# A change to a kernel

A Trainium2 kernel in raw Bass. Each change is traced through the code before it is run; then its result is given, and at the end why.

## The inputs

The reference program's inputs, by name, type and shape:

~~~text
x: float32 [12500, 160]
src: int32 [212500]
dst: int32 [212500]
edge_attr_3: float32 [212500, 3]
edge_attr_4: float32 [212500, 4]
edge_attr_64: float32 [212500, 64]
node_vec1: float32 [12500, 1]
L0_gnn_ln1_w0: float32 [64]
L0_gnn_ln1_b0: float32 [64]
L0_gnn_ln1_w1: float32 [32]
L0_gnn_ln2_w0: float32 [64]
L0_gnn_ln2_b0: float32 [64]
L0_gnn_ln2_w1: float32 [32]
L0_gnn_msrc_ws: float32 [64, 64]
L0_gnn_msrc_wv: float32 [32, 32]
L0_gnn_mdst_ws: float32 [64, 64]
L0_gnn_mdst_bs: float32 [64]
L0_gnn_mdst_wv: float32 [32, 32]
L0_gnn_rw1: float32 [64, 64]
L0_gnn_rb1: float32 [64]
L0_gnn_rg1: float32 [64]
L0_gnn_rbe1: float32 [64]
L0_gnn_rw2: float32 [64, 64]
L0_gnn_rb2: float32 [64]
L0_gnn_rg2: float32 [64]
L0_gnn_rbe2: float32 [64]
L0_gnn_rw3: float32 [64, 224]
L0_gnn_roff: float32 [224]
L0_gnn_lin_ws: float32 [96, 128]
L0_gnn_lin_bs: float32 [128]
L0_gnn_lin_wv: float32 [128, 32]
L0_gnn_alpha_dot: float32 [8, 8]
L0_gnn_proj_ws: float32 [64, 64]
L0_gnn_proj_bs: float32 [64]
L0_gnn_proj_wv: float32 [32, 32]
L0_gnn_f1_ws: float32 [64, 192]
L0_gnn_f1_bs: float32 [192]
L0_gnn_f1_wv: float32 [32, 64]
L0_gnn_f2_ws: float32 [128, 64]
L0_gnn_f2_bs: float32 [64]
L0_gnn_f2_wv: float32 [64, 32]
L1_gnn_lin1_ws: float32 [64, 64]
L1_gnn_lin1_wv: float32 [32, 32]
L1_gnn_fc_w1: float32 [64, 64]
L1_gnn_fc_w2: float32 [64, 224]
L1_gnn_sc_ws: float32 [64, 96]
L1_gnn_sc_wv: float32 [32, 32]
L1_gnn_lin2_ws: float32 [96, 96]
L1_gnn_lin2_wv: float32 [128, 32]
~~~

## The kernel

This version passes the check below. Parts that the changes do not touch are left out, as marked.

~~~python
from contextlib import ExitStack
import numpy as np
import concourse.bass as bass
from concourse import mybir
F32 = mybir.dt.float32
I32 = mybir.dt.int32
BF16 = mybir.dt.bfloat16
ALU = mybir.AluOpType
ACT = mybir.ActivationFunctionType
AX = mybir.AxisListType
P = 128
Q = 32
NODES, EDGES = 12500, 212500
S, V, D = 64, 32, 3
VD = V * D
FEAT = S + VD
# ... lines 17 to 20 left out
UNIT = 4
# ... lines 22 to 26 left out
NB = 7
# ... lines 28 to 44 left out
AGG_A, AGG_B = S + VD + V + P, 2 * P
AGG = AGG_A + AGG_B
CONV_PLANES = (1, 2, 0, 1)
PLANE_AT = (3, 1, 2)
def bc(ap, axis, n):
    a = ap.unsqueeze(axis)
    shape = list(a.shape)
    shape[axis] = n
# ... lines 53 to 58 left out
    def sb(self, name, shape, dt=F32):
        return self.ctx.enter_context(self.nc.sbuf_tensor(f"{self.tag}_{name}", shape, dt))
# ... lines 61 to 68 left out
class Chain:
    def __init__(self, engine, sem, turn=0, per=0):
        self.engine, self.sem, self.base, self.n, self.per = engine, sem, turn * per, 0, per
    def link(self, ins):
        self.n += 1
        ins.then_inc(self.sem, 1)
        self.engine.wait_ge(self.sem, self.base + self.n)
    def close(self):
        assert self.n == self.per, (self.n, self.per)
def hold(engine, passed, *waits):
    for s, value in waits:
        engine.wait_ge(s, value)
    engine.sem_inc(passed, 1)
def load_kron(eng, done, dst, row, col, w):
    k, m = w.shape
    for d in range(D):
        eng.dma_start(dst[row + d:row + D * k:D, col + d:col + D * m:D], w,
                      allow_slow_non_contiguous=True).then_inc(done, 16)
    return D * 16
def load_planes(eng, done, dst, col, w, planes):
    k, m = w.shape
    for n, d in enumerate(planes):
        eng.dma_start(dst[d:D * k:D, col + n * m:col + n * m + m], w).then_inc(done, 16)
# ... lines 92 to 98 left out
def phase_steps(nc, tag, tiles, cols, cover, dst_first, dst_last, step_tile, step_block, step_base):
    with ExitStack() as ctx:
# ... lines 101 to 116 left out
        loaded, numbered, counted, table_done, stored = (
            a.sem(n) for n in ("loaded", "numbered", "counted", "table_done", "stored"))
        with nc.Block() as block:
            @block.sync
            def _(sp):
                sp.dma_start(di[:, 0, :], spread(dst_first)).then_inc(loaded, 16)
                sp.dma_start(di[:, 1, :], spread(dst_last)).then_inc(loaded, 16)
                sp.wait_ge(table_done, 1)
                for n, where in enumerate((step_tile, step_block)):
                    sp.dma_start(where.rearrange("(c p) -> p c", p=P), ti[:, n, :],
                                 allow_slow_non_contiguous=True).then_inc(stored, 16)
                sp.dma_start(step_base.rearrange("(c p) -> p c", p=P), tf[:, 2, :],
                             allow_slow_non_contiguous=True).then_inc(stored, 16)
# ... lines 130 to 134 left out
            def _(dve):
# ... lines 136 to 138 left out
                dve.wait_ge(loaded, 32)
# ... lines 140 to 177 left out
    return s.activation(stat, log, ACT.Exp, scale=-0.5)
# ... lines 179 to 187 left out
        cols = slice(b % 4 * P, b % 4 * P + P)
        t.transpose(banks[0:VD, 2 + b // 4, cols], src[:, b, S:FEAT], ident[:, :])
        last = t.transpose(banks[0:S, b // 4, cols], src[:, b, 0:S], ident[:, :])
    return last
def turned(banks, rows, first):
    for n, cols in enumerate((4 * P, (NB - 4) * P)):
        yield banks[0:rows, first + n, 0:cols], slice(n * 4 * P, n * 4 * P + cols)
def make_identity(nc, pool, ident, cleared, ready):
    nc.gpsimd.memset(ident[:, :], 0.0).then_inc(cleared, 1)
# ... lines 197 to 199 left out
def phase_nodes_in(nc, x, w, src_table, dst_feat):
    with ExitStack() as ctx:
        a = Arena(nc, ctx, "nin")
        banks = a.banks()
        ident = a.sb("ident", [P, P])
        w_s = a.sb("w_s", [S, 2 * S])
        w_v = a.sb("w_v", [VD, 2 * VD])
        bias = a.sb("bias", [P, S])
        g_s, b_s = a.sb("g_s", [S, 1]), a.sb("b_s", [S, 1])
        g_v = a.sb("g_v", [VD, 1])
        xb = a.sb("xb", [P, NB, FEAT])
        cs = a.sb("cs", [P, NB, FEAT])
        sq = a.sb("sq", [P, NB, FEAT])
# ... lines 213 to 219 left out
        (cleared, ident_ready, zeroed, weights, x_ready, summed, rooted, normed, turned_pe, turned_sb, mapped,
         dst_kept, src_kept, stored, dve_chain, act_chain, sp_passed) = (a.sem(n) for n in (
             "cleared", "ident_ready", "zeroed", "weights", "x_ready", "summed", "rooted", "normed", "turned_pe",
             "turned_sb", "mapped", "dst_kept", "src_kept", "stored", "dve_chain", "act_chain", "sp_passed"))
        xr = x.rearrange("(i j p) f -> i p j f", j=NB, p=P)
        tr = src_table.rearrange("(i j p) f -> i p j f", j=NB, p=P)
        with nc.Block() as block:
# ... lines 227 to 231 left out
            def _(sp):
# ... lines 233 to 237 left out
                for d in range(D):
                    sp.dma_start(g_v[d:VD:D, :], col_of(w["ln1_w1"])).then_inc(weights, 16)
# ... lines 240 to 244 left out
                with sp.Fori(0, NODE_ITERS) as i:
                    sp.dma_start(xb[:, :, :], xr[i]).then_inc(x_ready, 16)
# ... lines 247 to 250 left out
            def _(dve):
                v = nc.vector
                v.memset(dst_feat[:, BLOCKS, :], 0.0)
                with dve.Fori(0, NODE_ITERS) as i:
                    c = Chain(dve, dve_chain, i, 5)
                    dve.wait_ge(x_ready, 16 * i + 16)
                    eq_norm_sums(v, c, xb, mu, cs, sq, stat).then_inc(summed, 1)
                    c.close()
                    dve.wait_ge(rooted, i + 1)
                    eq_norm_apply(v, c, xb, cs, stat, xn).then_inc(normed, 1)
# ... lines 261 to 269 left out
            def _(act):
                s = nc.scalar
                s.preload_act_table_set(TABLES)
                with act.Fori(0, NODE_ITERS) as i:
                    c = Chain(act, act_chain, i, 1)
                    act.wait_ge(summed, i + 1)
                    inverse_root(s, c, stat[:, :, :], log[:, :, :]).then_inc(rooted, 1)
# ... lines 277 to 281 left out
                    last.then_inc(turned_sb, 1)
# ... lines 283 to 289 left out
            def _(pe):
# ... lines 291 to 293 left out
                with pe.Fori(0, NODE_ITERS) as i:
                    pe.wait_ge(normed, i + 1)
                    turn_features(t, banks, xn, ident).then_inc(turned_pe, 1)
                    pe.wait_ge(turned_sb, i + 1)
# ... lines 298 to 303 left out
def phase_edges(nc, attention, x_table, esT, src_dst, geometry, step_tile, step_block, step_base, w,
                dst_feat=None, messages=None, keyed=None, sums=None):
    g_cols = D if attention else D + 1
    ls = 2 * S if attention else S + V
# ... lines 308 to 313 left out
    with ExitStack() as ctx:
        a = Arena(nc, ctx, "att" if attention else "conv")
        banks = a.banks()
        BX, BV, BM, BW, BT, BL = 0, 1, 2, 3, 4, 6
        ident, number = a.sb("ident", [P, P]), a.sb("number", [P, P])
# ... lines 319 to 333 left out
        sq, rs, xn, z, e = (a.sb(n, [P, UNIT * P]) for n in ("sq", "rs", "xn", "z", "e"))
# ... lines 335 to 363 left out
        (cleared, ident_ready, zeroed, weights, prepared, tables, prep_chain, es_landed, x_done, v_done, sq_done,
# ... lines 365 to 367 left out
         ea_done, u2_done, r2_done, sl_done, ad_done, post_done, agg_done, acc_done, first_ready, sp_passed, pool_passed) = (sem[n] for n in names)
# ... lines 369 to 377 left out
        with nc.Block() as block:
            @block.sync
            def _(sp):
                def load(dst, source, slow=False):
                    sp.dma_start(dst, source, allow_slow_non_contiguous=slow).then_inc(weights, 16)
# ... lines 383 to 448 left out
                with sp.Fori(0, ITERS) as i:
                    for h in range(2):
# ... lines 451 to 453 left out
                        load_half(k, h, wait_idx, lambda: hold(sp, sp_passed, (prod_done, k - 1)))
# ... lines 455 to 496 left out
            def _(pe):
# ... lines 498 to 505 left out
                def net_var(j, n):
                    pe.wait_ge(sq_done, layers * j + n + 1)
                    t.matmul(banks[:, BV, :], mean[:, :], sq[:, :], start=True, stop=True).then_inc(v_done, 1)
# ... lines 509 to 549 left out
                def linear(k):
                    pe.wait_ge(bev_done, 3 * k + 3)
                    for u in range(UNIT):
# ... lines 553 to 555 left out
                        if attention:
                            t.matmul(out[:, OUT_S:OUT_V], ones3[:, :], bias3[:, 1, 0:ls], start=False, stop=False,
                                     skip_group_check=True)
                        t.matmul(out[:, OUT_S:OUT_V + VD], chT[:, 1, cols], w_b[:, :], start=False, stop=False,
                                 skip_group_check=True)
                        last = t.matmul(out[:, OUT_V:OUT_V + VD], chT[0:VD, 2, cols], w_c[:, :], start=False, stop=True,
                                        skip_group_check=True)
# ... lines 563 to 605 left out
            def _(act):
                s = nc.scalar
                s.preload_act_table_set(TABLES)
                def square(j, n):
                    act.wait_ge(x_done, layers * j + n + 1)
                    s.activation(sq[:, :], banks[:, BX, :], ACT.Square, bias=net_cols[:, n, 0:1]).then_inc(sq_done, 1)
                def inverse_deviation(j, n):
                    act.wait_ge(v_done, layers * j + n + 1)
                    s.activation(rs[:, :], banks[:, BV, :], ACT.Ln, bias=net_cols[:, n, 3:4]).then_inc(log_done, 1)
                    act.wait_ge(log_done, layers * j + n + 1)
                    s.activation(rs[:, :], rs[:, :], ACT.Exp, scale=-0.5).then_inc(rs_done, 1)
                def sigmoid(j, n, between=lambda pair: None):
# ... lines 618 to 623 left out
                    s.activation(e[:, :], z[:, :] if norms else banks[:, BX, :], ACT.Exp, scale=-1.0).then_inc(e_done, 1)
                    between(0)
                    act.wait_ge(e_done, count)
                    s.activation(e[:, :], e[:, :], ACT.Ln, bias=1.0).then_inc(u_done, 1)
                    between(1)
                    act.wait_ge(u_done, count)
                    s.activation(e[:, :], e[:, :], ACT.Exp, scale=-1.0).then_inc(r_done, 1)
                def onehot_out(k, h):
                    act.wait_ge(ohT_done, k + 1)
                    s.activation(onehotT[:, :], banks[:, BT, :], ACT.Copy).then_inc(oht_done, 1)
                    act.wait_ge(glen_done, k + 1)
                    s.activation(glog[:, :], glen[h][:, :], ACT.Ln).then_inc(glog_done, 1)
                    act.wait_ge(glog_done, k + 1)
                    s.activation(glen[h][:, :], glog[:, :], ACT.Exp, scale=-0.5).then_inc(gr_done, 1)
# ... lines 638 to 645 left out
                def channels_out(k):
                    for c, rows in enumerate((P, P, VD)):
                        act.wait_ge(bt_done, 3 * k + c + 1)
                        s.activation(chT[0:rows, c, :], banks[0:rows, BT + c % 2, :], ACT.Copy).then_inc(bev_done, 1)
                def scalars_out(k, h, i):
# ... lines 651 to 653 left out
                    for pair in range(2):
                        bank = banks[:, BL + pair, :].rearrange("p (u c) -> p u c", u=2)
                        us = slice(2 * pair, 2 * pair + 2)
                        if attention:
                            s.activation(ea[:, us, :], bank[:, :, OUT_S:OUT_S + S], ACT.Exp, scale=-1.0).then_inc(ea_done, 1)
# ... lines 659 to 662 left out
                    if attention:
                        act.wait_ge(ea_done, 2 * k + 2)
                        s.activation(ea[:, :, :], ea[:, :, :], ACT.Ln, bias=1.0).then_inc(u2_done, 1)
                        act.wait_ge(u2_done, k + 1)
                        s.activation(ea[:, :, :], ea[:, :, :], ACT.Exp, scale=-1.0).then_inc(r2_done, 1)
# ... lines 668 to 698 left out
            def _(dve):
# ... lines 700 to 729 left out
                else:
# ... lines 731 to 734 left out
                    f_s, f_v = 0.25 * float(S + V) ** -0.5, 0.25 * float(4 * V) ** -0.5
# ... lines 736 to 860 left out
                def accumulate(k):
                    bs = [dve.value_load(blocks_sb[0:1, bass.ds(UNIT * k + u, 1)], min_val=0, max_val=BLOCKS)
                          for u in range(UNIT)]
                    for u in range(UNIT):
                        if u % 2 == 0:
                            dve.wait_ge(agg_done, 2 * k + u // 2 + 1)
                        at = sums[:, bass.ds(bs[u], 1), :].rearrange("p a f -> p (a f)")
# ... lines 868 to 913 left out
def phase_softmax(nc, keyed):
    L = STEPS
    with ExitStack() as ctx:
        a = Arena(nc, ctx, "smax")
        banks = a.banks()
        ident = a.sb("ident", [P, P])
# ... lines 920 to 928 left out
        (cleared, ident_ready, edge_set, loaded, chain, ends_ready, ends_turned, carried, enter_turned, shifted,
         exped, stored) = (a.sem(n) for n in (
             "cleared", "ident_ready", "edge_set", "loaded", "chain", "ends_ready", "ends_turned", "carried",
             "enter_turned", "shifted", "exped", "stored"))
        rows = keyed.rearrange("(q l) f -> q l f", l=L)
        with nc.Block() as block:
# ... lines 935 to 939 left out
            def _(sp):
                sp.dma_start(kd[:, :, :], rows).then_inc(loaded, 16)
                sp.wait_ge(edge_set, 1)
                sp.dma_start(keyx[1:P, 0:1], rows[0:P - 1, L - 1, HEADS:KEYED],
                             allow_slow_non_contiguous=True).then_inc(loaded, 16)
                sp.dma_start(keyx[0:P - 1, L + 1:L + 2], rows[1:P, 0, HEADS:KEYED],
                             allow_slow_non_contiguous=True).then_inc(loaded, 16)
                sp.wait_ge(exped, 1)
                sp.dma_start(rows, kd[:, :, :]).then_inc(stored, 16)
                sp.wait_ge(stored, 16)
            @block.vector
            def _(dve):
                v = nc.vector
                c = Chain(dve, chain)
                dve.wait_ge(loaded, 48)
# ... lines 955 to 957 left out
                for turn in range(2):
                    lo = turn
# ... lines 960 to 984 left out
            def _(pe):
                t = nc.tensor
                pe.wait_ge(ident_ready, 1)
                for turn in range(2):
# ... lines 989 to 994 left out
                    t.transpose(banks[:, 1, 0:HEADS], enters, ident[0:HEADS, 0:HEADS]).then_inc(enter_turned, 1)
            @block.scalar
            def _(act):
                nc.scalar.preload_act_table_set(TABLES)
                act.wait_ge(shifted, 1)
                nc.scalar.activation(kd[:, :, 0:HEADS], kd[:, :, 0:HEADS], ACT.Exp).then_inc(exped, 1)
def phase_attend(nc, messages, keyed, step_block, step_base, sums):
    BANK = 3
    with ExitStack() as ctx:
        a = Arena(nc, ctx, "attend")
        banks = a.banks()
# ... lines 1006 to 1013 left out
        (tables, numbered, rel_done, oh_done, wm_done, agg_done, acc_done, sp_passed) = (a.sem(n) for n in (
# ... lines 1015 to 1017 left out
        with nc.Block() as block:
# ... lines 1019 to 1071 left out
            def _(dve):
# ... lines 1073 to 1083 left out
                def accumulate(j, h):
                    dve.wait_ge(agg_done, j + 1)
                    for u in range(ITER):
                        b = dve.value_load(blocks_sb[0:1, bass.ds(ITER * j + u, 1)], min_val=0, max_val=BLOCKS)
                        at = sums[:, bass.ds(b, 1), :].rearrange("p a f -> p (a f)")
# ... lines 1089 to 1103 left out
def phase_nodes_mid(nc, x, attr, w, w1, sums, x_mid, src_table):
    F1 = 2 * P + S
    F1S, F1V = P + S, S * D
    W = 29
    with ExitStack() as ctx:
        a = Arena(nc, ctx, "mid")
        banks = a.banks()
        ident = a.sb("ident", [P, P])
# ... lines 1112 to 1115 left out
        g_s, b_s, g_v = a.sb("g_s", [S, 1]), a.sb("b_s", [S, 1]), a.sb("g_v", [VD, 1])
        attr_sb = a.sb("attr_sb", [P, BLOCKS])
        at = a.sb("at", [P, NB])
        xb, cs, xn, x1, out = (a.sb(n, [P, NB, FEAT]) for n in ("xb", "cs", "xn", "x1", "out"))
        ff, eb = a.sb("ff", [P, NB, F1S + F1V]), a.sb("eb", [P, NB, F1S])
# ... lines 1121 to 1128 left out
        xr, xo, tr = (q.rearrange("(i j p) f -> i p j f", j=NB, p=P) for q in (x, x_mid, src_table))
# ... lines 1130 to 1136 left out
        with nc.Block() as block:
# ... lines 1138 to 1144 left out
            def _(sp):
                done = q("weights")
                n = 0
                for dst, src in ((proj_s[:, :], w["proj_ws"]), (proj_b[:, :], spread(w["proj_bs"])),
# ... lines 1149 to 1152 left out
                    sp.dma_start(dst, src).then_inc(done, 16)
                    n += 16
                for d in range(D):
                    sp.dma_start(g_v[d:VD:D, :], col_of(w["ln2_w1"])).then_inc(done, 16)
# ... lines 1157 to 1163 left out
                sp.wait_ge(done, n)
                assert n == 16 * W
                with sp.Fori(0, NODE_ITERS) as i:
                    sp.dma_start(xb[:, :, :], xr[i]).then_inc(q("x_ready"), 16)
# ... lines 1168 to 1173 left out
            def _(dve):
                v = nc.vector
                dve.wait_ge(q("weights"), 16 * W)
                v.tensor_scalar(l1_s[:, :], l1_s[:, :], float(S) ** -0.5, None, ALU.mult)
                v.tensor_scalar(l1_v[:, :], l1_v[:, :], float(V) ** -0.5, None, ALU.mult)
                with dve.Fori(0, NODE_ITERS) as i:
# ... lines 1180 to 1196 left out
                    eq_norm_sums(v, c, x1, mu, cs, out, stat).then_inc(q("summed"), 1)
                    wait(dve, "rooted", i)
                    eq_norm_apply(v, c, x1, cs, stat, xn).then_inc(q("normed"), 1)
# ... lines 1200 to 1205 left out
                    v.tensor_tensor(ff[:, :, 0:F1S], ff[:, :, 0:F1S], bc(at[:, :], 2, F1S), ALU.mult).then_inc(q("ffs_done"), 1)
                    wait(dve, "exped", i)
                    c.link(v.tensor_scalar(eb[:, :, :], eb[:, :, :], 1.0, None, ALU.add))
                    c.link(v.reciprocal(eb[:, :, :], eb[:, :, :]))
                    v.tensor_tensor(ff[:, :, 0:P], ff[:, :, 0:P], eb[:, :, 0:P], ALU.mult)
                    for b in range(NB):
                        fv = ff[:, b, F1S:].rearrange("p (c d) -> p c d", d=D)
                        last = v.tensor_tensor(fv, fv, bc(eb[:, b, P:F1S], 2, D), ALU.mult)
                    last.then_inc(q("gated"), 1)
                    wait(dve, "mapped2", i)
                    for bank, b, n in groups(6):
                        last = v.tensor_tensor(cs[:, b:b + n, :], banks[:, bank, 0:n * FEAT].rearrange("p (b f) -> p b f", b=n),
                                               bc(at[:, b:b + n], 2, FEAT), ALU.mult)
                    c.link(last)
                    c.link(v.tensor_tensor(out[:, :, 0:S], bc(f2_b[:, :], 1, NB), bc(at[:, :], 2, S), ALU.mult))
                    c.link(v.tensor_tensor(cs[:, :, 0:S], cs[:, :, 0:S], out[:, :, 0:S], ALU.add))
                    c.link(v.tensor_tensor(cs[:, :, :], cs[:, :, :], x1[:, :, :], ALU.add))
                    c.link(v.tensor_tensor(x1[:, :, :], cs[:, :, :], xb[:, :, :], ALU.add))
                    full_norm_sums(v, c, x1, mu, cs, out, stat).then_inc(q("summed2"), 1)
# ... lines 1225 to 1227 left out
                    for bank, b, n in groups(4, 2):
                        last = v.tensor_tensor(ho[:, b:b + n, :], banks[:, bank, 0:n * CONV_ROW].rearrange("p (b f) -> p b f", b=n),
                                               bc(at[:, b:b + n], 2, CONV_ROW), ALU.mult)
                    last.then_inc(q("h_done"), 1)
                    c.close()
            @block.scalar
            def _(act):
                s = nc.scalar
                s.preload_act_table_set(TABLES)
                def copy_out(turned_sem, out_sem, i):
                    wait(act, turned_sem, i)
                    for p, cols in turned(banks, S, 0):
                        s.activation(sT[0:S, cols], p, ACT.Copy)
                    for p, cols in turned(banks, VD, 2):
                        last = s.activation(vT[:, cols], p, ACT.Copy)
                    last.then_inc(q(out_sem), 1)
                act.wait_ge(q("weights"), 16 * W)
                with act.Fori(0, NODE_ITERS) as i:
                    c = Chain(act, q("achain"), i, 2)
                    copy_out("turned1", "out1", i)
                    wait(act, "summed", i)
                    inverse_root(s, c, stat[:, :, :], log[:, :, :]).then_inc(q("rooted"), 1)
                    wait(act, "turned2", i)
                    for p, cols in turned(banks, S, 0):
                        s.activation(sT[0:S, cols], p, ACT.Identity, bias=b_s[:, :], scale=g_s[:, :])
                    for p, cols in turned(banks, VD, 2):
                        last = s.activation(vT[:, cols], p, ACT.Identity, scale=g_v[:, :])
                    last.then_inc(q("out2"), 1)
                    wait(act, "ffs_done", i)
                    s.activation(eb[:, :, :], ff[:, :, 0:F1S], ACT.Exp, scale=-1.0).then_inc(q("exped"), 1)
                    wait(act, "turned3", i)
                    for first, dst, rows in ((0, sT, P), (2, vT, VD), (4, v2T, VD)):
                        for p, cols in turned(banks, rows, first):
                            last = s.activation(dst[0:rows, cols], p, ACT.Copy)
# ... lines 1262 to 1265 left out
                    c.close()
            @block.tensor
            def _(pe):
                t = nc.tensor
                pe.wait_ge(q("ident_ready"), 1)
                pe.wait_ge(q("weights"), 16 * W)
                def two_maps(first, per, n, ws, wv, out_sem, done_sem, i):
                    wait(pe, out_sem, i)
                    for b in range(NB):
                        p = banks[:, first + b // per, b % per * n:b % per * n + n]
                        cols = slice(b * P, b * P + P)
# ... lines 1277 to 1279 left out
                with pe.Fori(0, NODE_ITERS) as i:
                    wait(pe, "ns_done", i)
                    turn_features(t, banks, xn, ident).then_inc(q("turned1"), 1)
                    two_maps(4, 3, FEAT, proj_s, proj_v, "out1", "projected", i)
                    wait(pe, "normed", i)
                    turn_features(t, banks, xn, ident).then_inc(q("turned2"), 1)
                    wait(pe, "out2", i)
                    for b in range(NB):
                        p = banks[:, (4 + b) % 8, :]
                        cols = slice(b * P, b * P + P)
# ... lines 1290 to 1293 left out
                    for first, lo, hi in ((0, 0, P), (2, F1S, F1S + VD), (4, F1S + VD, F1S + 2 * VD)):
                        for b in range(NB):
                            last = t.transpose(banks[0:hi - lo, first + b // 4, b % 4 * P:b % 4 * P + P], ff[:, b, lo:hi], ident[:, :])
                    last.then_inc(q("turned3"), 1)
                    wait(pe, "out3", i)
                    for b in range(NB):
                        p = bank3(6, b)
                        cols = slice(b * P, b * P + P)
# ... lines 1302 to 1306 left out
                    turn_features(t, banks, out, ident).then_inc(q("turned4"), 1)
                    two_maps(4, 2, CONV_ROW, l1_s, l1_v, "out4", "mapped3", i)
def phase_conv(nc, x_table, esT, record, step_tile, step_block, step_base, w1, agg):
    T = 2 * PAIR_ITER
# ... lines 1311 to 1313 left out
    with ExitStack() as ctx:
        a = Arena(nc, ctx, "conv")
        banks = a.banks()
# ... lines 1317 to 1326 left out
        scaled = [a.sb(f"scaled{h}", [P, T, D, P]) for h in range(2)]
        p0, dot = a.sb("p0", [P, T, D, V]), [a.sb(f"dot{h}", [P, T, V]) for h in range(2)]
        prod = [a.sb(f"prod{h}", [P, 2, O_S2 + V]) for h in range(2)]
        acc = [a.sb(f"acc{h}", [P, AGG]) for h in range(2)]
        (zeroed, numbered, tables, weights, scaled_w, prep, x_done, hid_done, w_done, prod_done, agg_done, acc_done,
         oh_done, soh_done, src0_done, dot_done, dst_done, rel_done, p_done, half_done, stored, sp_passed, pool_passed) = (
            a.sem(n) for n in ("zeroed", "numbered", "tables", "weights", "scaled_w", "prep", "x_done", "hid_done",
                               "w_done", "prod_done", "agg_done", "acc_done", "oh_done", "soh_done", "src0_done",
                               "dot_done", "dst_done", "rel_done", "p_done", "half_done", "stored", "sp_passed",
# ... lines 1336 to 1341 left out
        rows = agg.rearrange("(b p) f -> b p f", p=P)
        W = 2 * (1 + 4)
        with nc.Block() as block:
            @block.sync
            def _(sp):
# ... lines 1347 to 1351 left out
                fc2 = w1["fc_w2"]
                for h in range(2):
                    r = slice(h * S, h * S + S)
                    sp.dma_start(net[r, r], w1["fc_w1"]).then_inc(weights, 16)
# ... lines 1356 to 1370 left out
                with sp.Fori(0, PAIR_ITERS // 2) as i:
                    for h in range(2):
                        it = 2 * i + h
                        hold(sp, sp_passed, (x_done, it + 1), (soh_done, it + 1), (src0_done, it + 1), (dot_done, it + 1),
                             (src_landed[h], 16 * T * (i + 1)))
                        load(it + 2, h)
                        for n in range(PAIR_ITER):
                            g = PAIR_ITER * it + n
                            b = sp.value_load(blocks_sb[0:1, bass.ds(g, 1)], min_val=0, max_val=BLOCKS)
                            hold(sp, sp_passed, (acc_done, 4 + 2 * (g + 1)), (stored, 32 + 16 * g))
                            sp.dma_start(rows[bass.ds(b, 1), :, :].rearrange("a p f -> (a p) f"), acc[n % 2][:, :])\
# ... lines 1382 to 1387 left out
            def _(pool):
# ... lines 1389 to 1392 left out
                def gather(h, turn):
                    hold(pool, pool_passed, (rec_landed[h], 16 * PAIR_ITER * (turn + 1)))
# ... lines 1395 to 1407 left out
            def _(pe):
# ... lines 1409 to 1414 left out
                def edge_weights(g, h, n, it):
                    pe.wait_ge(hid_done, it + 1)
                    pe.wait_ge(prod_done, g + 1)
                    cols = slice(n * P, n * P + P)
# ... lines 1419 to 1421 left out
                def aggregate(g, h, n, it):
# ... lines 1423 to 1427 left out
                    for u in range(2):
                        p = prod[n % 2][:, u, :]
                        t.matmul(banks[:, first, 0:AGG_A - P], onehot[h][:, 2 * n + u, :], p[:, O_P:O_S2 + V],
                                 start=u == 0, stop=False, skip_group_check=True)
                        last = t.matmul(banks[:, first, AGG_A - P:AGG_A], scaled[h][:, 2 * n + u, 0, :], p[:, 0:P],
                                        start=False, stop=u == 1, skip_group_check=True)
                    last.then_inc(agg_done, 1)
                    for u in range(2):
                        p = prod[n % 2][:, u, :]
                        t.matmul(banks[:, second, 0:P], scaled[h][:, 2 * n + u, 1, :], p[:, V:V + P],
                                 start=u == 0, stop=False, skip_group_check=True)
                        last = t.matmul(banks[:, second, P:2 * P], scaled[h][:, 2 * n + u, 2, :], p[:, 2 * V:2 * V + P],
                                        start=False, stop=u == 1, skip_group_check=True)
# ... lines 1441 to 1457 left out
            def _(act):
# ... lines 1459 to 1463 left out
                def scale_onehots(it, h):
# ... lines 1465 to 1467 left out
                    for u in range(T):
                        for d in range(D):
                            last = s.activation(scaled[h][:, u, d, :], onehot[h][:, u, :], ACT.Copy,
                                                scale=geo[h][:, u, PLANE_AT[d]:PLANE_AT[d] + 1])
                    last.then_inc(soh_done, 1)
                def scale_sources(it, h, turn):
                    act.wait_ge(src_landed[h], 16 * T * (turn + 1))
                    for u in range(T):
                        last = s.activation(src[h][:, u, 1, 0:FEAT], src[h][:, u, 0, 0:FEAT], ACT.Copy,
                                            scale=geo[h][:, u, 0:1])
# ... lines 1478 to 1488 left out
            def _(dve):
# ... lines 1490 to 1512 left out
                def products(g, h, n, it):
# ... lines 1514 to 1518 left out
                    us = slice(2 * n, 2 * n + 2)
# ... lines 1520 to 1532 left out
                def accumulate(g, h, n):
# ... lines 1534 to 1536 left out
                    for part, (lo, hi) in enumerate(((0, AGG_A), (AGG_A, AGG))):
                        dve.wait_ge(agg_done, 2 + 2 * g + part + 1)
                        v.scalar_tensor_tensor(new[:, lo:hi], old[:, lo:hi], k, banks[:, BA + 2 * (n % 2) + part, 0:hi - lo],
# ... lines 1540 to 1546 left out
                dve.wait_ge(weights, 16 * W)
                f = float(S) ** -0.5
# ... lines 1549 to 1552 left out
                    .then_inc(scaled_w, 1)
                dve.wait_ge(prep, 1)
                dve.wait_ge(numbered, 1)
                one_hots(0, 0, 0)
                dots(0, 0, 0)
                products(0, 0, 0, 0)
                with dve.Fori(0, PAIR_ITERS // 2) as i:
                    for h in range(2):
                        it = 2 * i + h
                        for n in range(PAIR_ITER):
                            g = PAIR_ITER * it + n
                            if n < PAIR_ITER - 1:
                                products(g + 1, h, n + 1, it)
                            else:
                                products(g + 1, 1 - h, 0, it + 1)
                            if n == 0:
                                one_hots(it + 1, 1 - h, i + h)
                            accumulate(g, h, n)
                            if n == 2:
# ... lines 1572 to 1588 stand in the diff
        at = a.sb("at", [P, NB])
# ... lines 1590 to 1640 stand in the diff
                def store(i, h):
                    hold(sp, q("sp_passed"), (q("y_done"), i + 1))
                    sp.dma_start(yr[i], yb[h][:, :, :]).then_inc(stored[h], 16)
                with sp.Fori(0, NODE_ITERS // 2 - 1) as i:
                    for h in range(2):
                        store(2 * i + h, h)
                        load(2 * i + 2 + h, h)
                for h in range(2):
                    store(NODE_ITERS - 2 + h, h)
                for h in range(2):
                    sp.wait_ge(stored[h], 16 * (NODE_ITERS // 2 + 1))
            @block.tensor
            def _(pe):
# ... lines 1654 to 1684 stand in the diff
                pe.wait_ge(q("scaled"), 1)
                turn(0, 0, 0)
                with pe.Fori(0, NODE_ITERS // 2 - 1) as i:
                    maps(2 * i)
                    turn(2 * i + 1, 1, i)
                    maps(2 * i + 1)
                    turn(2 * i + 2, 0, i + 1)
                maps(NODE_ITERS - 2)
                turn(NODE_ITERS - 1, 1, NODE_ITERS // 2 - 1)
                maps(NODE_ITERS - 1)
            @block.scalar
# ... lines 1696 to 1713 stand in the diff
                turned_out(0, range(PARTS))
                with act.Fori(0, NODE_ITERS - 1) as i:
                    exponent(i)
                    turned_out(i + 1, range(5))
                    root(i)
                    turned_out(i + 1, range(5, PARTS))
                exponent(NODE_ITERS - 1)
                root(NODE_ITERS - 1)
            @block.vector
            def _(dve):
# ... lines 1724 to 1739 stand in the diff
                        n = min(2, NB - g)
                        last = v.tensor_tensor(pre[:, g:g + n, :], banks[:, 4 + g // 2, 0:n * M].rearrange("p (b f) -> p b f", b=n),
# ... lines 1742 to 1755 stand in the diff
                    v.tensor_tensor(yb[h][:, :, :], cs[:, :, :], bc(stat[:, 0, :], 2, FEAT), ALU.mult).then_inc(q("y_done"), 1)
                    c.close()
                with dve.Fori(0, NODE_ITERS // 2) as i:
                    for h in range(2):
                        finish(2 * i + h, h, i)
L0 = ["ln1_w0", "ln1_b0", "ln1_w1", "ln2_w0", "ln2_b0", "ln2_w1", "msrc_ws", "msrc_wv", "mdst_ws", "mdst_bs",
      "mdst_wv", "rw1", "rb1", "rg1", "rbe1", "rw2", "rb2", "rg2", "rbe2", "rw3", "roff", "lin_ws", "lin_bs",
      "lin_wv", "alpha_dot", "proj_ws", "proj_bs", "proj_wv", "f1_ws", "f1_bs", "f1_wv", "f2_ws", "f2_bs", "f2_wv"]
L1 = ["lin1_ws", "lin1_wv", "fc_w1", "fc_w2", "sc_ws", "sc_wv", "lin2_ws", "lin2_wv"]
def build(nc, t, y):
    w = {n: t["L0_gnn_" + n] for n in L0}
    w1 = {n: t["L1_gnn_" + n] for n in L1}
    def scratch(name, shape, dt=F32):
        return nc.dram_tensor(name, shape, dt, kind="Internal").ap()
    step_tile, step_block = scratch("step_tile", (TABLE,), I32), scratch("step_block", (TABLE,), I32)
    step_base = scratch("step_base", (TABLE,))
    pair_tile, pair_block = scratch("pair_tile", (PAIR_TABLE,), I32), scratch("pair_block", (PAIR_TABLE,), I32)
    pair_base = scratch("pair_base", (PAIR_TABLE,))
    src_table, x_mid = (scratch(n, (BLOCKS * P, FEAT)) for n in ("src_table", "x_mid"))
    conv_table = scratch("conv_table", (BLOCKS * P, CONV_ROW))
    agg = scratch("agg", ((BLOCKS + 1) * P, AGG))
# ... lines 1777 to 1788 left out
    with nc.sbuf_tensor("att_sums", [P, BLOCKS + 1, MSG], F32) as sums:
        phase_attend(nc, messages, keyed, step_block, step_base, sums)
        phase_nodes_mid(nc, t["x"], t["attr"], w, w1, sums, x_mid, conv_table)
    phase_conv(nc, conv_table, t["esT"], t["conv_rec"], pair_tile, pair_block, pair_base, w1, agg)
    phase_nodes_out(nc, x_mid, t["attr"], w1, agg, y)
def kernel(**inputs):
    import concourse.bacc as bacc
    from concourse.bass_utils import run_bass_kernel_spmd
    def padded(a, rows, fill=0):
        a = np.ascontiguousarray(a)
        out = np.full((rows,) + a.shape[1:], fill, a.dtype)
        out[:a.shape[0]] = a
# ... lines 1801 to 1821 left out
    tensors = {name: nc.dram_tensor("in_" + name, a.shape, mybir.dt.from_np(a.dtype), kind="ExternalInput").ap()
# ... lines 1823 to 1827 left out
~~~

## The check

Each version is built for the chip and then run in the instruction-level simulator with its race detector on. The run must end, and the outputs must be finite and agree with the reference within bounds. A version can fail by a data race, a semaphore race, a deadlock, NaN or inf, wrong values, a read of memory that it has not written, or a refusal by the build. The simulator fills memory that was never written with NaN and refuses most reads of bytes that still belong to an earlier tile.

## Change 1, to the kernel above

~~~diff
--- before.py
+++ after.py
@@ -1572,17 +1572,17 @@
                                 dots(it + 1, 1 - h, i + h)
 def phase_nodes_out(nc, x_mid, attr, w1, agg, y):
     M = S + V + VD
-    CHUNKS = ((0, S + 2 * V), (S + 2 * V, AGG_A - P), (AGG_A - P, AGG_A), (AGG_A, AGG_A + P), (AGG_A + P, AGG))
-    PARTS = len(CHUNKS) + 2
+    ROW = AGG + FEAT
+    PARTS = -(-ROW // P)
+    WIDTH = [min(P, ROW - k * P) for k in range(PARTS)]
+    FIRST = [0, 0, S + V, S + V, 0, S + V]
     with ExitStack() as ctx:
         a = Arena(nc, ctx, "out")
         banks = a.banks()
         ident = a.sb("ident", [P, P])
-        sc_s, sc_v = a.sb("sc_s", [S, S + V]), a.sb("sc_v", [VD, VD])
-        big = [a.sb(f"big{k}", [hi - lo, M]) for k, (lo, hi) in enumerate(CHUNKS)]
+        big = [a.sb(f"big{k}", [P, M]) for k in range(PARTS)]
         attr_sb = a.sb("attr_sb", [P, BLOCKS])
-        xb = [a.sb(f"xb{h}", [P, NB, FEAT]) for h in range(2)]
-        ag = [a.sb(f"ag{h}", [P, NB, AGG]) for h in range(2)]
+        row = [a.sb(f"row{h}", [P, NB, ROW]) for h in range(2)]
         yb = [a.sb(f"yb{h}", [P, NB, FEAT]) for h in range(2)]
         cs, sq, x1 = (a.sb(n, [P, NB, FEAT]) for n in ("cs", "sq", "x1"))
         pre, eb = a.sb("pre", [P, NB, M]), a.sb("eb", [P, NB, S + V])
@@ -1590,51 +1590,54 @@
         mu, stat, log = a.sb("mu", [P, NB]), a.sb("stat", [P, 2, NB]), a.sb("log", [P, 2, NB])
         turnedT = a.sb("turnedT", [P, PARTS, NB * P])
         names = ("cleared ident_ready zeroed weights scaled chain achain turned_pe turned_sb mapped pre_done exped "
-                 "summed rooted y_done sp_passed pe_passed").split()
+                 "summed rooted y_done sp_passed pe_passed rchain").split()
         sem = {n: a.sem(n) for n in names}
         q = lambda n: sem[n]
         wait = lambda e, n, i: e.wait_ge(sem[n], i + 1)
         loaded = [a.sem(f"loaded{h}") for h in range(2)]
         stored = [a.sem(f"stored{h}") for h in range(2)]
         xr, yr, ar = (r.rearrange("(i j p) f -> i p j f", j=NB, p=P) for r in (x_mid, y, agg[0:BLOCKS * P, :]))
-        W = 16 * (2 + D + 3 + 2 + 3 * D)
+        W = 16 * (2 + D + 3 + 2 + 3 * D + 3)
         with nc.Block() as block:
             @block.gpsimd
             def _(pool):
                 make_identity(nc, pool, ident, q("cleared"), q("ident_ready"))
-                for t in [sc_v] + big:
+                for t in big:
                     last = nc.gpsimd.memset(t[:, :], 0.0)
                 last.then_inc(q("zeroed"), 1)
             @block.sync
             def _(sp):
                 done = q("weights")
-                def comp(k, rows, w, c):
-                    sp.dma_start(big[k][rows[0]:rows[1], S + V + c:M:D], w, allow_slow_non_contiguous=True).then_inc(done, 16)
+                def put(at, w, c=None):
+                    n = w.shape[0]
+                    while n:
+                        k, r = at // P, at % P
+                        m = min(n, P - r)
+                        cols = slice(0, S + V) if c is None else slice(S + V + c, M, D)
+                        sp.dma_start(big[k][r:r + m, cols], w[w.shape[0] - n:w.shape[0] - n + m, :],
+                                     allow_slow_non_contiguous=c is not None).then_inc(done, 16)
+                        at, n = at + m, n - m
                 def load(i, h):
-                    sp.dma_start(xb[h][:, :, :], xr[i]).then_inc(loaded[h], 16)
-                    sp.dma_start(ag[h][:, :, :], ar[i]).then_inc(loaded[h], 16)
+                    sp.dma_start(row[h][:, :, AGG:ROW], xr[i]).then_inc(loaded[h], 16)
+                    sp.dma_start(row[h][:, :, 0:AGG], ar[i]).then_inc(loaded[h], 16)
                 load(0, 0)
                 load(1, 1)
-                sp.dma_start(sc_s[:, :], w1["sc_ws"]).then_inc(done, 16)
                 sp.dma_start(attr_sb[:, :], attr).then_inc(done, 16)
                 sp.wait_ge(q("zeroed"), 1)
-                load_kron(sp, done, sc_v, 0, 0, w1["sc_wv"])
                 ls, lv = w1["lin2_ws"], w1["lin2_wv"]
                 v1, v2, v3 = lv[0:S, :], lv[S:S + V, :], lv[S + V:S + 2 * V, :]
-                sp.dma_start(big[0][0:S, 0:S + V], ls[0:S, :]).then_inc(done, 16)
-                comp(0, (S, S + V), v2, 1)
-                comp(0, (S + V, P), v2, 2)
-                comp(1, (0, V), v2, 0)
-                sp.dma_start(big[1][V:2 * V, 0:S + V], ls[S:S + V, :]).then_inc(done, 16)
-                comp(2, (0, V), v3, 2)
-                comp(2, (V, 2 * V), v3, 1)
-                comp(2, (2 * V, P), v1, 0)
-                comp(3, (0, V), v3, 0)
-                comp(3, (V, V + S), v1, 1)
-                comp(3, (V + S, P), v3, 2)
-                comp(4, (0, S), v1, 2)
-                comp(4, (S, S + V), v3, 1)
-                comp(4, (S + V, P), v3, 0)
+                put(0, ls[0:S, :])
+                for n in range(D):
+                    put(S + n * V, v2, CONV_PLANES[n])
+                put(S + VD, ls[S:S + V, :])
+                at_ = S + VD + V
+                for w, c in ((v3, 2), (v3, 1), (v1, 0), (v3, 0), (v1, 1), (v3, 2), (v1, 2), (v3, 1), (v3, 0)):
+                    put(at_, w, c)
+                    at_ += w.shape[0]
+                put(AGG, w1["sc_ws"])
+                for d in range(D):
+                    sp.dma_start(big[PARTS - 1][d:VD:D, S + V + d:M:D], w1["sc_wv"],
+                                 allow_slow_non_contiguous=True).then_inc(done, 16)
                 for h in range(2):
                     sp.sem_inc(stored[h], 16)
                 sp.wait_ge(done, W)
@@ -1654,31 +1657,20 @@
                 t = nc.tensor
                 def turn(i, h, turn_no):
                     pe.wait_ge(loaded[h], 32 * (turn_no + 1))
-                    for c, (source, lo, hi) in enumerate([(ag[h], lo, hi) for lo, hi in CHUNKS] +
-                                                         [(xb[h], 0, S), (xb[h], S, FEAT)]):
-                        free = PARTS * i + c - (2 if c != 1 else 3)
-                        if c == 0:
-                            free = PARTS * i - 1
-                        hold(pe, q("pe_passed"), (q("turned_sb"), free + 3))
+                    for c in range(PARTS):
+                        hold(pe, q("pe_passed"), (q("turned_sb"), PARTS * i + c + 1))
                         for b in range(NB):
-                            last = t.transpose(banks[0:hi - lo, c % 2 * 2 + b // 4, b % 4 * P:b % 4 * P + P],
-                                               source[:, b, lo:hi], ident[:, :])
+                            last = t.transpose(banks[0:WIDTH[c], c % 2 * 2 + b // 4, b % 4 * P:b % 4 * P + P],
+                                               row[h][:, b, c * P:c * P + WIDTH[c]], ident[:, :])
                         last.then_inc(q("turned_pe"), 1)
                 def maps(i):
                     pe.wait_ge(q("turned_sb"), PARTS * (i + 1) + 2)
                     pe.wait_ge(q("pre_done"), i + 1)
-                    for b in range(NB):
-                        out = banks[:, 4 + b // 2, b % 2 * M:b % 2 * M + M]
-                        cols = slice(b * P, b * P + P)
-                        def part(k, rows, w, lo, hi, start=False, stop=False):
-                            return t.matmul(out[:, lo:hi], turnedT[0:rows, k, cols], w[:, :][:, lo:hi] if w in big else w[:, :],
-                                            start=start, stop=stop, skip_group_check=True)
-                        part(0, P, big[0], 0, M, start=b % 2 == 0)
-                        part(1, 2 * V, big[1], 0, M)
-                        for k in range(2, 5):
-                            part(k, P, big[k], S + V, M)
-                        part(5, S, sc_s, 0, S + V)
-                        last = part(6, VD, sc_v, S + V, M, stop=b % 2 == 1 or b == NB - 1)
+                    for k in range(PARTS):
+                        for b in range(NB):
+                            out = banks[:, 4 + b // 2, b % 2 * M + FIRST[k]:b % 2 * M + M]
+                            last = t.matmul(out, turnedT[0:WIDTH[k], k, b * P:b * P + P], big[k][0:WIDTH[k], FIRST[k]:M],
+                                            start=k == 0 and b % 2 == 0, stop=k == PARTS - 1, skip_group_check=True)
                     last.then_inc(q("mapped"), 1)
                 pe.sem_inc(q("turned_sb"), 2)
                 pe.wait_ge(q("ident_ready"), 1)
@@ -1696,18 +1688,21 @@
             def _(act):
                 s = nc.scalar
                 s.preload_act_table_set(TABLES)
-                rows = [hi - lo for lo, hi in CHUNKS] + [S, VD]
                 def turned_out(i, parts):
                     for c in parts:
                         act.wait_ge(q("turned_pe"), PARTS * i + c + 1)
-                        for p, cols in turned(banks, rows[c], c % 2 * 2):
-                            last = s.activation(turnedT[0:rows[c], c, cols], p, ACT.Copy)
+                        for p, cols in turned(banks, WIDTH[c], c % 2 * 2):
+                            last = s.activation(turnedT[0:WIDTH[c], c, cols], p, ACT.Copy)
                         last.then_inc(q("turned_sb"), 1)
                 def exponent(i):
                     act.wait_ge(q("pre_done"), i + 2)
-                    s.activation(eb[:, :, :], pre[:, :, 0:S + V], ACT.Exp, scale=-1.0).then_inc(q("exped"), 1)
+                    c = Chain(act, q("achain"), i, 2)
+                    c.link(s.activation(eb[:, :, :], pre[:, :, 0:S + V], ACT.Exp, scale=-1.0))
+                    c.link(s.activation(eb[:, :, :], eb[:, :, :], ACT.Ln, bias=1.0))
+                    s.activation(eb[:, :, :], eb[:, :, :], ACT.Exp, scale=-1.0).then_inc(q("exped"), 1)
+                    c.close()
                 def root(i):
-                    c = Chain(act, q("achain"), i, 1)
+                    c = Chain(act, q("rchain"), i, 1)
                     wait(act, "summed", i)
                     inverse_root(s, c, stat[:, 0, :], log[:, 0, :]).then_inc(q("rooted"), 1)
                     c.close()
@@ -1724,16 +1719,15 @@
                 v = nc.vector
                 dve.wait_ge(q("weights"), W)
                 f_s, f_v = 0.25 * float(S + V) ** -0.5, 0.25 * float(4 * V) ** -0.5
-                for k, lo, hi, f in ((0, 0, S, f_s), (0, S, P, f_v), (1, 0, V, f_v), (1, V, 2 * V, f_s),
-                                     (2, 0, V, -f_v), (2, V, 2 * V, f_v), (2, 2 * V, P, f_v),
-                                     (3, 0, V, -f_v), (3, V, 2 * V, f_v), (3, 2 * V, P, f_v),
-                                     (4, 0, S, f_v), (4, S, S + V, -f_v), (4, S + V, P, f_v)):
+                g_s, g_v = float(S) ** -0.5, float(V) ** -0.5
+                for k, lo, hi, f in ((0, 0, S, f_s), (0, S, P, f_v), (1, 0, V, f_v), (1, V, S, f_s), (1, S, S + V, -f_v),
+                                     (1, S + V, P, f_v), (2, 0, S, f_v), (2, S, S + V, -f_v), (2, S + V, P, f_v),
+                                     (3, 0, S, f_v), (3, S, P, f_v), (4, 0, V, -f_v), (4, V, S, f_v), (4, S, P, g_s)):
                     v.tensor_scalar(big[k][lo:hi, :], big[k][lo:hi, :], f, None, ALU.mult)
-                v.tensor_scalar(sc_s[:, :], sc_s[:, :], float(S) ** -0.5, None, ALU.mult)
-                v.tensor_scalar(sc_v[:, :], sc_v[:, :], float(V) ** -0.5, None, ALU.mult).then_inc(q("scaled"), 1)
+                v.tensor_scalar(big[5][0:VD, :], big[5][0:VD, :], g_v, None, ALU.mult).then_inc(q("scaled"), 1)
                 dve.sem_inc(q("pre_done"), 1)
                 def finish(i, h, turn_no):
-                    c = Chain(dve, q("chain"), i, 10)
+                    c = Chain(dve, q("chain"), i, 8)
                     c.link(v.tensor_copy(at[:, :], attr_sb[:, bass.ds(i * NB, NB)]))
                     wait(dve, "mapped", i)
                     for g in range(0, NB, 2):
@@ -1742,14 +1736,12 @@
                                                bc(at[:, g:g + n], 2, M), ALU.mult)
                     last.then_inc(q("pre_done"), 1)
                     wait(dve, "exped", i)
-                    c.link(v.tensor_scalar(eb[:, :, :], eb[:, :, :], 1.0, None, ALU.add))
-                    c.link(v.reciprocal(eb[:, :, :], eb[:, :, :]))
                     v.tensor_tensor(sq[:, :, 0:S], pre[:, :, 0:S], eb[:, :, 0:S], ALU.mult)
                     c.link(v.tensor_tensor(sq[:, :, S:FEAT].rearrange("p b (c d) -> p b c d", d=D),
                                            pre[:, :, S + V:M].rearrange("p b (c d) -> p b c d", d=D),
                                            bc(eb[:, :, S:S + V], 3, D), ALU.mult))
                     dve.wait_ge(loaded[h], 32 * (turn_no + 1))
-                    c.link(v.tensor_tensor(x1[:, :, :], sq[:, :, :], xb[h][:, :, :], ALU.add))
+                    c.link(v.tensor_tensor(x1[:, :, :], sq[:, :, :], row[h][:, :, AGG:ROW], ALU.add))
                     full_norm_sums(v, c, x1, mu, cs, sq, stat).then_inc(q("summed"), 1)
                     wait(dve, "rooted", i)
                     dve.wait_ge(stored[h], 16 * (turn_no + 1))
~~~

### Trace

1. Hunks in order.
 - Layout: `xb` and `ag` merge into `row[h]` with `ROW = AGG + FEAT`; five `big` plus `sc_s`, `sc_v` become six `big` of `[P, M]`; `PARTS` is redefined, and `WIDTH` and `FIRST` are new.
 - Semaphores: `rchain` is new, and `W` gains `+ 3`.
 - Pool: the memset list becomes `big` only.
 - SP: `comp` becomes `put`, the loads go into `row[h]`, and the weight DMAs are rewritten onto `weights`.
 - PE: `turn` and `maps` change (banks 0 to 3 and 4 to 7, `turned_sb`, `turned_pe`).
 - ACT: `turned_out` uses `WIDTH`; `exponent` becomes a three-step sigmoid on `achain`; `root` moves to `rchain`.
 - DVE: the scaling table changes, `Chain` goes from 10 to 8, add and reciprocal go, and the residual comes from `row`.

2. Constants. S=64, V=32, D=3, VD=96, FEAT=160, M=64+32+96=192. AGG_A=64+96+32+128=320, AGG_B=256, AGG=576, ROW=736. `PARTS = -(-736 // 128)` = 6, and WIDTH is 128 five times and then 96. Space: `row` takes 2·7·736·4 = 41216 bytes per partition, which is what `xb` plus `ag` took (8960+32256). Six `big` take 4608, equal to the former 3840+768. `turnedT` loses one part of 3584 bytes. No growth.

3. Does each row of `big` get the right weight? Old chunk starts are 0, 128, 192, 320, 448.
 - Old rows: 0–63 `ls`; 64, 96 and 128 are v2 with c=1, 2, 0; 160–191 `ls[S:S+V]`; 192 v3/2, 224 v3/1, 256 v1/0, 320 v3/0, 352 v1/1, 416 v3/2, 448 v1/2, 512 v3/1, 544 v3/0.
 - New: `put(S + n * V, v2, CONV_PLANES[n])` gives 64/1, 96/2, 128/0. The loop starting at `at_` = 192 lists the same nine pairs and ends at 576.
 - `put(AGG, w1["sc_ws"])` lands at k=4, rows 64–127, matching x scalars at row columns 576–639. The kron loop fills `big[5]` rows 0–95 for columns 640–735.
 The mapping agrees.

4. Do the scale factors follow the rows? Negative rows were 192–223, 320–351 and 512–543. New negatives are `(1, S, S + V, -f_v)` = 192–223, `(2, S, S + V, -f_v)` = 320–351 and `(4, 0, V, -f_v)` = 512–543. `(4, S, P, g_s)` covers `sc_ws`, and `big[5][0:VD]` takes g_v. Starts are 0, 32, 64 or 96. Closed.

5. Does the weight count reach `W`? `W = 16 * (2 + D + 3 + 2 + 3 * D + 3)` = 16·(2+3+3+2+9+3) = 16·22 = 352.
 Each `.then_inc(done, 16)`, counted:
 - `attr_sb`: 1 (total 1).
 - `put(0, ls[0:S, :])`: k=0, r=0, m=64: 1 (total 2).
 - three v2 puts at 64, 96, 128, with r=64, 96, 0 and 32 rows each: 3 (total 5).
 - `put(S + VD, ...)` at 160, r=32, 32 rows: 1 (total 6).
 - 192: k=1, r=64, 1. 224: r=96, m=min(32,32), 1. 256: k=2, r=0, 64 rows, 1. 320: r=64, 1. Total 10.
 - 352: k=2, r=96, n=64, so m=min(64,32)=32; then at=384, k=3, r=0, m=32: 2 DMAs. Total 12.
 - 416: k=3, r=32, 1. 448: r=64, 64 rows exactly to 128, 1. 512: k=4, r=0, 1. 544: r=32, 1. Total 16.
 - `put(AGG, sc_ws)` at 576: r=64, m=64, 1. Total 17.
 - `for d in range(D)` on `big[PARTS - 1]`: 3. Total 20.
 Twenty DMAs give 320, not 352.

6. Is the count off because a DMA lies elsewhere? The old code resolves it. It had `sc_s` 1, `attr_sb` 1, `load_kron` 3, two `ls` and twelve `comp` = 19, and its `W` was 16·19 = 304, exactly. So no unseen line adds to `weights` there. The diff prints the whole SP run from `done = q("weights")` to `sp.wait_ge(done, W)` without a gap, and the loads of `row` increment `loaded[h]` instead. The new code removes one (`sc_s`), adds one (`sc_ws`) and adds one split, giving 20, while `W` rose by three to 22. The Trainium skill's DMA page says a DMA's completion counts 16 on its semaphore in total, so splitting over engines does not raise the sum.

7. Consequence. `sp.wait_ge(done, W)` stands at 320 of 352 for ever. `dve.wait_ge(q("weights"), W)` is DVE's first wait, so the `tensor_scalar` lines never run and `scaled` stays 0. PE then stops at `pe.wait_ge(q("scaled"), 1)` before `turn(0, 0, 0)`, and ACT stops in `turned_out(0, range(PARTS))` on `turned_pe` ≥ 1. No engine can raise `weights` any further.

8. Remaining places, briefly.
 - `turn`: tile (i, c) reuses the banks of the part two earlier, so it needs 6i+c−1 completions plus the 2 from `pe.sem_inc(q("turned_sb"), 2)`, which is `PARTS * i + c + 1`. For i=1, c=0 that is 7: parts 0–4 copied. PARTS is even, so the bank parity carries over. Closed.
 - `maps`: `start=k == 0 and b % 2 == 0`. For b=1, k=0 the bits are clear from b=0's start, so it overwrites columns 192–383; later k accumulate. FIRST of 96 skips the scalar columns 0–95 of parts whose scalar weights are zero. Closed by the first-matmul rule of the PSUM page.
 - ACT: `c.link` twice per turn against per=2, with `rchain` apart for `root`. Each in-place pass on `eb` waits for the one before.
 - DVE: two links leave and 10 becomes 8. `row[h][:, :, AGG:ROW]` is guarded by `loaded[h]`.
 - Memset to DMA: DMAs into `big` follow `sp.wait_ge(q("zeroed"), 1)`, and all six tiles are in the Pool list.

9. Weighing. Nothing in steps 2 to 4 or 8 points to a build refusal, a race or a wrong value. The shortfall of 32 on `weights` is certain on every schedule and is met in the setup of `phase_nodes_out`, before any output is stored. The forecast is a hang: SP and DVE wait for 352, and PE and ACT wait behind DVE.

Verdict before the run: it deadlocks (chance of passing: 3 in 100).

### Result

The version deadlocked.

~~~text
DeadlockException: Deadlock detected!
simulate(): machine quiescent with 29 timeline(s) still parked — deadlock:
  core 0 I-5709: parked on SemWait { wait: SyncWait { sync_type: semaphore, id: 103, ant_name: Some("out_weights"), wait_mode: sem_ge_imm, wait_value: Some(352), wait_reg: None }, receive_overhead_ns: 0 }
  core 0 I-5771: parked on SemWait { wait: SyncWait { sync_type: semaphore, id: 104, ant_name: Some("out_scaled"), wait_mode: sem_ge_imm, wait_value: Some(1), wait_reg: None }, receive_overhead_ns: 12 }
  core 0 I-6219: parked on SemWait { wait: SyncWait { sync_type: semaphore, id: 107, ant_name: Some("out_turned_pe"), wait_mode: sem_ge_imm, wait_value: Some(1), wait_reg: None }, receive_overhead_ns: 8 }
  core 0 I-6308: parked on SemWait { wait: SyncWait { sync_type: semaphore, id: 103, ant_name: Some("out_weights"), wait_mode: sem_ge_imm, wait_value: Some(352), wait_reg: None }, receive_overhead_ns: 7 }
[cut]
~~~

## Trying a fix

Step 5 found it: `out_weights` is parked at 352, while twenty DMAs raise it to 320. The waits for `out_scaled` and `out_turned_pe` at 1 follow, as step 7 says; the message is cut after four. `W` must count twenty, so its `+ 3` becomes `+ 1`.

~~~diff
--- before.py
+++ after.py
@@ -1598,5 +1598,5 @@
         stored = [a.sem(f"stored{h}") for h in range(2)]
         xr, yr, ar = (r.rearrange("(i j p) f -> i p j f", j=NB, p=P) for r in (x_mid, y, agg[0:BLOCKS * P, :]))
-        W = 16 * (2 + D + 3 + 2 + 3 * D + 3)
+        W = 16 * (2 + D + 3 + 2 + 3 * D + 1)
         with nc.Block() as block:
             @block.gpsimd
~~~

`W` becomes 16·20 = 320, the full total, so both waits on `weights` open only after every weight and `attr_sb` have landed. Nothing is allocated or reordered. The risk is what the hang hid: the new row offsets, the `FIRST` columns, the sigmoid on `achain` with two links, and the chain of 8. Recounted, these agree, and the bank reuse waits cover the part two earlier, so a pass is likely. Chance of passing: 90 in 100.

The patched version passed the check.

The run confirms that 320 is reached and that both waits on `weights` open; the checked outputs agree with the reference, and the patched version was not run on a chip. The patch cures the fault: the wait still covers all twenty DMAs, and neither an overlap nor a part of the change is given up. The other hunks passed together in this run; none was tested alone. The recount of the chain of 8 rests partly on lines left out, among them those of `full_norm_sums`: the print shows only that two links leave while 10 becomes 8.

## Why change 1 failed

The deciding rule comes from code and message: a `sem_ge_imm` wait passes only once its semaphore has reached its value. Before the change the constant, 16·19, equalled its 19 DMAs, and that protected the same two waits. A chip would hang likewise (not run), since by the Trainium skill's DMA page each such DMA adds 16 in total.

The trace in hindsight. Step 5 decided it with its count of the DMAs, and step 6 confirmed the method by recounting the old 19 and noting that the SP run is printed without a gap. The patched version changes only `W` and passes, so the simulator raised nothing against the row mapping, scale signs, bank reuse and `Chain` counts of steps 3, 4 and 8. Step 8 did not examine the reuse of `turnedT` by the next turn's copies. In the code, `exponent(i)` waits for `pre_done` at `i + 2`, which comes after `mapped` of turn i, before ACT copies the parts of turn i + 1.

To carry over. When a change rewrites a list of DMAs that each add 16 to one semaphore, count the issued DMAs one by one, with every piece into which a helper splits one, and compare 16 times that count with the constant that the engines wait for. A constant above the total hangs; one below it can open the wait before all the data has landed.
